# Embedding gathers run further ahead, using the still-empty upper slices of emb_t as landing space, with more gather semaphores and new waits on the Pool queue

A Trainium2 kernel in raw Bass, reviewed for correctness before it was run.

## The reference

~~~python
import numpy as np
import jax
import jax.numpy as jnp
def _softmax(x, axis=-1):
    return jax.nn.softmax(x, axis=axis)
def _gelu(x):
    return jax.nn.gelu(x, approximate=True)
def _silu(x):
    return jax.nn.silu(x)
def _sigmoid(x):
    return jax.nn.sigmoid(x)
def _layernorm(x, axis=-1, eps=1e-05):
    m = jnp.mean(x, axis=axis, keepdims=True)
    v = jnp.var(x, axis=axis, keepdims=True)
    return (x - m) / jnp.sqrt(v + eps)
def _scatter_add(tgt, idx, src, axis=0):
    return tgt.at[idx].add(src)
def _segment_sum(src, seg, n):
    return jax.ops.segment_sum(src, seg, n)
kernel_name = 'mk_dlrm_tower_d1_rec_r8_616f02'
def setup_inputs(seed: int=0):
    np.random.seed(seed)
    _w = jnp.asarray
    def _rec_inputs():
        import jax
        import jax.numpy as jnp
        _tk = jax.random.key(seed)
        dense_ctx = jax.random.normal(jax.random.fold_in(_tk, 190), (2048, 16), jnp.float32)
        ids = jnp.stack([jax.random.randint(jax.random.fold_in(_tk, 200 + f), (2048,), 0, v, jnp.int32) for f, v in enumerate([1250, 1000, 1250, 125000, 1250, 12500, 1000, 1000, 1250, 125000, 1250, 125000, 12500, 12500, 12500, 1250, 1000, 12500, 12500, 1000, 12500, 1250, 1000, 1250, 1000, 1000, 1000, 1250, 1250, 1000, 1000, 1000, 1000, 1250, 1250, 1250, 1250, 1250, 1000, 1250])], axis=1)
        tbl_0 = 0.05 * jax.random.normal(jax.random.fold_in(_tk, 500 + 0), (1250, 64), jnp.float32)
        tbl_1 = 0.05 * jax.random.normal(jax.random.fold_in(_tk, 500 + 1), (1000, 64), jnp.float32)
        tbl_2 = 0.05 * jax.random.normal(jax.random.fold_in(_tk, 500 + 2), (1250, 64), jnp.float32)
        tbl_3 = 0.05 * jax.random.normal(jax.random.fold_in(_tk, 500 + 3), (125000, 64), jnp.float32)
        tbl_4 = 0.05 * jax.random.normal(jax.random.fold_in(_tk, 500 + 4), (1250, 64), jnp.float32)
        tbl_5 = 0.05 * jax.random.normal(jax.random.fold_in(_tk, 500 + 5), (12500, 64), jnp.float32)
        tbl_6 = 0.05 * jax.random.normal(jax.random.fold_in(_tk, 500 + 6), (1000, 64), jnp.float32)
        tbl_7 = 0.05 * jax.random.normal(jax.random.fold_in(_tk, 500 + 7), (1000, 64), jnp.float32)
        tbl_8 = 0.05 * jax.random.normal(jax.random.fold_in(_tk, 500 + 8), (1250, 64), jnp.float32)
        tbl_9 = 0.05 * jax.random.normal(jax.random.fold_in(_tk, 500 + 9), (125000, 64), jnp.float32)
        tbl_10 = 0.05 * jax.random.normal(jax.random.fold_in(_tk, 500 + 10), (1250, 64), jnp.float32)
        tbl_11 = 0.05 * jax.random.normal(jax.random.fold_in(_tk, 500 + 11), (125000, 64), jnp.float32)
        tbl_12 = 0.05 * jax.random.normal(jax.random.fold_in(_tk, 500 + 12), (12500, 64), jnp.float32)
        tbl_13 = 0.05 * jax.random.normal(jax.random.fold_in(_tk, 500 + 13), (12500, 64), jnp.float32)
        tbl_14 = 0.05 * jax.random.normal(jax.random.fold_in(_tk, 500 + 14), (12500, 64), jnp.float32)
        tbl_15 = 0.05 * jax.random.normal(jax.random.fold_in(_tk, 500 + 15), (1250, 64), jnp.float32)
        tbl_16 = 0.05 * jax.random.normal(jax.random.fold_in(_tk, 500 + 16), (1000, 64), jnp.float32)
        tbl_17 = 0.05 * jax.random.normal(jax.random.fold_in(_tk, 500 + 17), (12500, 64), jnp.float32)
        tbl_18 = 0.05 * jax.random.normal(jax.random.fold_in(_tk, 500 + 18), (12500, 64), jnp.float32)
        tbl_19 = 0.05 * jax.random.normal(jax.random.fold_in(_tk, 500 + 19), (1000, 64), jnp.float32)
        tbl_20 = 0.05 * jax.random.normal(jax.random.fold_in(_tk, 500 + 20), (12500, 64), jnp.float32)
        tbl_21 = 0.05 * jax.random.normal(jax.random.fold_in(_tk, 500 + 21), (1250, 64), jnp.float32)
        tbl_22 = 0.05 * jax.random.normal(jax.random.fold_in(_tk, 500 + 22), (1000, 64), jnp.float32)
        tbl_23 = 0.05 * jax.random.normal(jax.random.fold_in(_tk, 500 + 23), (1250, 64), jnp.float32)
        tbl_24 = 0.05 * jax.random.normal(jax.random.fold_in(_tk, 500 + 24), (1000, 64), jnp.float32)
        tbl_25 = 0.05 * jax.random.normal(jax.random.fold_in(_tk, 500 + 25), (1000, 64), jnp.float32)
        tbl_26 = 0.05 * jax.random.normal(jax.random.fold_in(_tk, 500 + 26), (1000, 64), jnp.float32)
        tbl_27 = 0.05 * jax.random.normal(jax.random.fold_in(_tk, 500 + 27), (1250, 64), jnp.float32)
        tbl_28 = 0.05 * jax.random.normal(jax.random.fold_in(_tk, 500 + 28), (1250, 64), jnp.float32)
        tbl_29 = 0.05 * jax.random.normal(jax.random.fold_in(_tk, 500 + 29), (1000, 64), jnp.float32)
        tbl_30 = 0.05 * jax.random.normal(jax.random.fold_in(_tk, 500 + 30), (1000, 64), jnp.float32)
        tbl_31 = 0.05 * jax.random.normal(jax.random.fold_in(_tk, 500 + 31), (1000, 64), jnp.float32)
        tbl_32 = 0.05 * jax.random.normal(jax.random.fold_in(_tk, 500 + 32), (1000, 64), jnp.float32)
        tbl_33 = 0.05 * jax.random.normal(jax.random.fold_in(_tk, 500 + 33), (1250, 64), jnp.float32)
        tbl_34 = 0.05 * jax.random.normal(jax.random.fold_in(_tk, 500 + 34), (1250, 64), jnp.float32)
        tbl_35 = 0.05 * jax.random.normal(jax.random.fold_in(_tk, 500 + 35), (1250, 64), jnp.float32)
        tbl_36 = 0.05 * jax.random.normal(jax.random.fold_in(_tk, 500 + 36), (1250, 64), jnp.float32)
        tbl_37 = 0.05 * jax.random.normal(jax.random.fold_in(_tk, 500 + 37), (1250, 64), jnp.float32)
        tbl_38 = 0.05 * jax.random.normal(jax.random.fold_in(_tk, 500 + 38), (1000, 64), jnp.float32)
        tbl_39 = 0.05 * jax.random.normal(jax.random.fold_in(_tk, 500 + 39), (1250, 64), jnp.float32)
        _rk = jax.random.fold_in(_tk, 7)
        W_top1 = 0.0354441 * jax.random.normal(jax.random.fold_in(_tk, 801), (796, 512), jnp.float32)
        W_top2 = 0.0441942 * jax.random.normal(jax.random.fold_in(_tk, 802), (512, 256), jnp.float32)
        W_top3 = 0.0625 * jax.random.normal(jax.random.fold_in(_tk, 803), (256, 1), jnp.float32)
        b_top1 = jnp.zeros((512,), jnp.float32)
        b_top2 = jnp.zeros((256,), jnp.float32)
        return (dense_ctx, ids, tbl_0, tbl_1, tbl_2, tbl_3, tbl_4, tbl_5, tbl_6, tbl_7, tbl_8, tbl_9, tbl_10, tbl_11, tbl_12, tbl_13, tbl_14, tbl_15, tbl_16, tbl_17, tbl_18, tbl_19, tbl_20, tbl_21, tbl_22, tbl_23, tbl_24, tbl_25, tbl_26, tbl_27, tbl_28, tbl_29, tbl_30, tbl_31, tbl_32, tbl_33, tbl_34, tbl_35, tbl_36, tbl_37, tbl_38, tbl_39, W_top1, b_top1, W_top2, b_top2, W_top3)
    dense_ctx, ids, tbl_0, tbl_1, tbl_2, tbl_3, tbl_4, tbl_5, tbl_6, tbl_7, tbl_8, tbl_9, tbl_10, tbl_11, tbl_12, tbl_13, tbl_14, tbl_15, tbl_16, tbl_17, tbl_18, tbl_19, tbl_20, tbl_21, tbl_22, tbl_23, tbl_24, tbl_25, tbl_26, tbl_27, tbl_28, tbl_29, tbl_30, tbl_31, tbl_32, tbl_33, tbl_34, tbl_35, tbl_36, tbl_37, tbl_38, tbl_39, W_top1, b_top1, W_top2, b_top2, W_top3 = _rec_inputs()
    def _L0_rec_setup():
        import jax, jax.numpy as jnp
        import numpy as np
        B, N, E = (1024, 40, 64)
        P = N * (N - 1) // 2
        def _pair_indices(n):
            row, col = ([], [])
            for i in range(n - 1):
                for j in range(i + 1, n):
                    row.append(i)
                    col.append(j)
            return (np.asarray(row), np.asarray(col))
        key = jax.random.key(seed)
        k1, k2 = jax.random.split(key)
        inputs = jax.random.normal(k1, (B, N, E), dtype=jnp.float32)
        std = float(np.sqrt(2.0 / (E + E)))
        param = jax.random.normal(k2, (E, P, E), dtype=jnp.float32) * std
        return {'inputs': inputs, 'param': param}
    _L0_rec_all = _L0_rec_setup()
    _L0_rec_in = {k: v for k, v in _L0_rec_all.items() if k in ('param',)}
    del _L0_rec_all
    return {'dense_ctx': dense_ctx, 'ids': ids, 'tbl_0': tbl_0, 'tbl_1': tbl_1, 'tbl_2': tbl_2, 'tbl_3': tbl_3, 'tbl_4': tbl_4, 'tbl_5': tbl_5, 'tbl_6': tbl_6, 'tbl_7': tbl_7, 'tbl_8': tbl_8, 'tbl_9': tbl_9, 'tbl_10': tbl_10, 'tbl_11': tbl_11, 'tbl_12': tbl_12, 'tbl_13': tbl_13, 'tbl_14': tbl_14, 'tbl_15': tbl_15, 'tbl_16': tbl_16, 'tbl_17': tbl_17, 'tbl_18': tbl_18, 'tbl_19': tbl_19, 'tbl_20': tbl_20, 'tbl_21': tbl_21, 'tbl_22': tbl_22, 'tbl_23': tbl_23, 'tbl_24': tbl_24, 'tbl_25': tbl_25, 'tbl_26': tbl_26, 'tbl_27': tbl_27, 'tbl_28': tbl_28, 'tbl_29': tbl_29, 'tbl_30': tbl_30, 'tbl_31': tbl_31, 'tbl_32': tbl_32, 'tbl_33': tbl_33, 'tbl_34': tbl_34, 'tbl_35': tbl_35, 'tbl_36': tbl_36, 'tbl_37': tbl_37, 'tbl_38': tbl_38, 'tbl_39': tbl_39, 'W_top1': W_top1, 'b_top1': b_top1, 'W_top2': W_top2, 'b_top2': b_top2, 'W_top3': W_top3, 'L0_rec_param': _L0_rec_in['param']}
def reference(dense_ctx, ids, tbl_0, tbl_1, tbl_2, tbl_3, tbl_4, tbl_5, tbl_6, tbl_7, tbl_8, tbl_9, tbl_10, tbl_11, tbl_12, tbl_13, tbl_14, tbl_15, tbl_16, tbl_17, tbl_18, tbl_19, tbl_20, tbl_21, tbl_22, tbl_23, tbl_24, tbl_25, tbl_26, tbl_27, tbl_28, tbl_29, tbl_30, tbl_31, tbl_32, tbl_33, tbl_34, tbl_35, tbl_36, tbl_37, tbl_38, tbl_39, W_top1, b_top1, W_top2, b_top2, W_top3, L0_rec_param):
    import jax
    import jax.numpy as jnp
    def _L0_rec_ref(inputs, param):
        import jax, jax.numpy as jnp
        import numpy as np
        B, N, E = (1024, 40, 64)
        P = N * (N - 1) // 2
        def _pair_indices(n):
            row, col = ([], [])
            for i in range(n - 1):
                for j in range(i + 1, n):
                    row.append(i)
                    col.append(j)
            return (np.asarray(row), np.asarray(col))
        n = inputs.shape[1]
        rowidx, colidx = _pair_indices(n)
        p = inputs[:, rowidx]
        q = inputs[:, colidx]
        out = jnp.einsum('bie,fie,bif->bi', p, param, q)
        return out[:, None, :]
    e = jnp.stack([tbl_0[ids[:, 0]], tbl_1[ids[:, 1]], tbl_2[ids[:, 2]], tbl_3[ids[:, 3]], tbl_4[ids[:, 4]], tbl_5[ids[:, 5]], tbl_6[ids[:, 6]], tbl_7[ids[:, 7]], tbl_8[ids[:, 8]], tbl_9[ids[:, 9]], tbl_10[ids[:, 10]], tbl_11[ids[:, 11]], tbl_12[ids[:, 12]], tbl_13[ids[:, 13]], tbl_14[ids[:, 14]], tbl_15[ids[:, 15]], tbl_16[ids[:, 16]], tbl_17[ids[:, 17]], tbl_18[ids[:, 18]], tbl_19[ids[:, 19]], tbl_20[ids[:, 20]], tbl_21[ids[:, 21]], tbl_22[ids[:, 22]], tbl_23[ids[:, 23]], tbl_24[ids[:, 24]], tbl_25[ids[:, 25]], tbl_26[ids[:, 26]], tbl_27[ids[:, 27]], tbl_28[ids[:, 28]], tbl_29[ids[:, 29]], tbl_30[ids[:, 30]], tbl_31[ids[:, 31]], tbl_32[ids[:, 32]], tbl_33[ids[:, 33]], tbl_34[ids[:, 34]], tbl_35[ids[:, 35]], tbl_36[ids[:, 36]], tbl_37[ids[:, 37]], tbl_38[ids[:, 38]], tbl_39[ids[:, 39]]], axis=1)
    z = _L0_rec_ref(e, L0_rec_param)
    z = z.reshape(z.shape[0], -1)
    h = jnp.concatenate([z, dense_ctx], axis=1)
    h = jnp.maximum(h @ W_top1 + b_top1, 0.0)
    h = jnp.maximum(h @ W_top2 + b_top2, 0.0)
    y = h @ W_top3
    return y
_drawn_inputs = setup_inputs
def setup_inputs(seed=0):
    import zlib
    import numpy as np
    out = dict(_drawn_inputs(seed))
    spreads = {'b_top1': (0.0, 0.1), 'b_top2': (0.0, 0.1)}
    factors = {}
    for name, (base, spread) in spreads.items():
        noise = np.random.default_rng([zlib.crc32(name.encode()), seed]).standard_normal(out[name].shape)
        drawn = base * np.exp(spread * noise) if base else spread * noise
        out[name] = jnp.asarray(drawn.astype(out[name].dtype))
    for name, factor in factors.items():
        out[name] = (out[name] * factor).astype(out[name].dtype)
    return out
~~~

## The kernel before

This version passed the check below.

~~~python
from contextlib import ExitStack
import numpy as np
import concourse.bass as bass
from concourse import mybir
F32 = mybir.dt.float32
F32R = mybir.dt.float32r
I32 = mybir.dt.int32
ALU = mybir.AluOpType
ACT = mybir.ActivationFunctionType
P = 128
FIELDS = 40
E = 64
BATCH = 2048
HALVES = 2
HALF = BATCH // HALVES
BT = HALF // P
CH = 512
NCH = HALF // CH
DENSE = 16
H1, H2 = 512, 256
TILES = [(c, k) for c in range(FIELDS) for k in range((c + 1) // 2)]
PAIRS = FIELDS // 2
NT = len(TILES)
GROUP = 4
NG = NT // GROUP
SLOTS = 16
KT = -(-NT // (GROUP * SLOTS))
W_TILES = 4
NW = NT // W_TILES
NAT_SLOTS = 2
U_SLOTS = 2
PROD_SLOTS = 8
PAIR_LAG = 4
RAW_SLOTS = 2
W_SLOTS = 4
WC = W_TILES * P // 2
Q_SLOTS = 2
Q_DMAS = 2
DENSE_ROW = 104
LAST = KT - 1
DMA = 16
def pair_index(r, c):
    return r * (2 * FIELDS - 1 - r) // 2 + c - r - 1
def z_rows():
    rows = np.full((KT, P), -1)
    for i, (c, k) in enumerate(TILES):
        block, j = divmod(i, GROUP * SLOTS)
        slot, group = divmod(j, GROUP)
        for half in range(2):
            if 2 * k + half < c:
                rows[block, 32 * group + 2 * slot + half] = pair_index(2 * k + half, c)
    return rows
def build(nc, tables, ids, w_pairs, w1, b1, w2, b2, w3, dense_t, identity, shifted_ones, out):
    assert NT % GROUP == 0 and NT % W_TILES == 0 and NT % PROD_SLOTS == 0
    assert PAIRS % NAT_SLOTS == 0 and NW % W_SLOTS == 0 and NW % RAW_SLOTS == 0 and PROD_SLOTS == 2 * GROUP
    with ExitStack() as ctx:
        def sb(name, shape, dt=F32):
            return ctx.enter_context(nc.sbuf_tensor(name, shape, dt))
        def ps(name, shape):
            return ctx.enter_context(nc.psum_tensor(name, shape, F32))
        def sem(name):
            return ctx.enter_context(nc.semaphore(name))
        ids_sb = sb("ids_sb", [P, FIELDS * BT], I32)
        nat = sb("nat", [P, NAT_SLOTS, BT, 2, E])
        emb_t = sb("emb_t", [P, FIELDS // 2, HALF])
        pair_parts = sb("pair_parts", [P, 2, HALF], F32R)
        pair_hi, pair_lo = pair_parts[:, 0, :], pair_parts[:, 1, :]
        q_parts = sb("q_parts", [P, Q_SLOTS, 2, HALF], F32R)
        w_raw = sb("w_raw", [P, RAW_SLOTS, WC])
        w_hi = sb("w_hi", [P, RAW_SLOTS, WC], F32R)
        w_lo = sb("w_lo", [P, RAW_SLOTS, WC], F32R)
        w_parts = sb("w_parts", [P, W_SLOTS, W_TILES * P], F32R)
        prod = sb("prod", [P, PROD_SLOTS, HALF])
        z_t = sb("z_t", [P, KT, HALF])
        w1_sb = sb("w1_sb", [P, KT, H1])
        w2_sb = sb("w2_sb", [P, H1 // P, H2])
        w3_sb = sb("w3_sb", [P, H2 // P])
        b1_sb = sb("b1_sb", [P, H1 // P])
        b2_sb = sb("b2_sb", [P, H2 // P])
        ident = sb("ident", [P, P])
        ones = sb("ones", [P, 62])
        h1 = [prod[:, 2 * n:2 * n + 2, :].rearrange("p a (m x) -> p (a m) x", x=CH) for n in range(NCH)]
        y_row = prod[0:1, PROD_SLOTS - 1, 0:CH]
        h2 = [prod[:, 2 * NCH + n, :].rearrange("p (m x) -> p m x", x=CH) for n in range(NCH)]
        u = ps("u", [P, U_SLOTS, NCH, CH])
        e_ps = ps("e_ps", [P, HALF])
        z_ps = ps("z_ps", [P, NCH, CH])
        u_banks = u[:, :, :, :].rearrange("p s n x -> p (s n) x")
        consts_loaded = sem("consts_loaded")
        ids_loaded = sem("ids_loaded")
        mlp_weights_loaded = sem("mlp_weights_loaded")
        dense_loaded = sem("dense_loaded")
        gathered = [sem(f"gathered_{s}") for s in range(NAT_SLOTS)]
        w_raw_loaded = [sem(f"w_raw_loaded_{s}") for s in range(RAW_SLOTS)]
        slot_taken = sem("slot_taken")
        transposed = sem("transposed")
        emb_ready = sem("emb_ready")
        pair_hi_ready = sem("pair_hi_ready")
        pair_lo_ready = sem("pair_lo_ready")
        q_loaded = [sem(f"q_loaded_{s}") for s in range(Q_SLOTS)]
        w_hi_placed = sem("w_hi_placed")
        w_lo_ready = sem("w_lo_ready")
        w_lo_placed = [sem(f"w_lo_placed_{s}") for s in range(W_SLOTS)]
        u_ready = sem("u_ready")
        prod_ready = sem("prod_ready")
        summed = sem("summed")
        z_copied = sem("z_copied")
        pad_set = sem("pad_set")
        h1_ready = sem("h1_ready")
        h1_relu = sem("h1_relu")
        h2_ready = sem("h2_ready")
        h2_relu = sem("h2_relu")
        y_ready = sem("y_ready")
        y_copied = sem("y_copied")
        y_stored = sem("y_stored")
        block = ctx.enter_context(nc.Block())
        def first_tile(c):
            return sum((cc + 1) // 2 for cc in range(c))
        def next_pair(i):
            c, k = TILES[i]
            return c // 2 + 1 if k == 0 and c < FIELDS - 2 and (c == 1 or c % 2 == 0) else 0
        def pair_lo_at(i):
            found = []
            for p in range(1, PAIRS):
                start = first_tile(2 * p - 2)
                for n in range(NCH):
                    at = start + max(min(PAIR_LAG + 2 * n, p - 2), 0)
                    at -= at % 2 if at > start + 1 else 0
                    if at == i:
                        found.append((p, n))
            return found
        def q_loads(half, c):
            a_lap = PAIRS - 1 if c % 2 == 0 else PAIRS
            return half * a_lap + (c // 2 if c % 2 == 0 else c // 2 + 1)
        @block.sync
        def _(sp):
            sp.dma_start(ident[:], identity).then_inc(consts_loaded, DMA)
            sp.dma_start(ones[:], shifted_ones).then_inc(consts_loaded, DMA)
            def load_w(half, lap, j):
                sp.wait_ge(w_lo_ready, lap * NW + max(j - RAW_SLOTS + 1, 0))
                sp.dma_start(w_raw[:, j % RAW_SLOTS, :], w_pairs[j]).then_inc(w_raw_loaded[j % RAW_SLOTS], DMA)
            def place_w_lo(half, lap, j):
                sp.wait_ge(w_lo_ready, lap * NW + j + 1)
                for part in range(2):
                    sp.dma_start(w_parts[E:P, j % W_SLOTS, part * WC:part * WC + WC].bitcast(F32),
                                 w_lo[part * E:part * E + E, j % RAW_SLOTS, :].bitcast(F32)
                                 ).then_inc(w_lo_placed[j % W_SLOTS], DMA)
            def load_q(half, lap, c):
                if c == 1:
                    sp.wait_ge(pair_lo_ready, lap + 1)
                elif c % 2 == 1:
                    sp.wait_ge(u_ready, lap * NT + first_tile(c - 1))
                else:
                    sp.wait_ge(prod_ready, lap * NT + max(first_tile(c - 1), 1))
                own = slice((c % 2) * E, (c % 2) * E + E)
                for to in range(2):
                    sp.dma_start(q_parts[to * E:to * E + E, c % Q_SLOTS, :, :].bitcast(F32),
                                 pair_parts[own, :, :].bitcast(F32)).then_inc(q_loaded[c % Q_SLOTS], DMA)
            with sp.Fori(0, HALVES) as half:
                lap = half + 1
                for j in range(RAW_SLOTS):
                    load_w(half, lap, j)
                for j in range(RAW_SLOTS):
                    place_w_lo(half, lap, j)
                    load_w(half, lap, j + RAW_SLOTS)
                load_q(half, lap, 1)
                for i, (c, k) in enumerate(TILES):
                    if k == 0 and c + 1 < FIELDS:
                        load_q(half, lap, c + 1)
                    j, at = divmod(i, W_TILES)
                    if at == 2 and j + RAW_SLOTS < NW:
                        place_w_lo(half, lap, j + RAW_SLOTS)
                    if at == 2 and j + 2 * RAW_SLOTS < NW:
                        load_w(half, lap, j + 2 * RAW_SLOTS)
        @block.gpsimd
        def _(pool):
            with pool.Fori(0, HALVES) as half:
                lap = half + 1
                pool.wait_ge(transposed, lap * PAIRS)
                pool.dma_start(ids_sb[:], ids[bass.ds(half, 1)].rearrange("a p n -> (a p) n")
                               ).then_inc(ids_loaded, DMA)
                pool.wait_ge(ids_loaded, half * DMA + DMA)
                for c in range(FIELDS):
                    p = c // 2
                    slot = p % NAT_SLOTS
                    if c % 2 == 0:
                        pool.wait_ge(transposed, lap * PAIRS + max(p - NAT_SLOTS + 1, 0))
                        pool.sem_inc(slot_taken, 1)
                    for t in range(BT):
                        col = c * BT + t
                        nc.gpsimd.indirect_dma_start(
                            out=nat[:, slot, t, c % 2, :], out_offset=None, in_=tables[c],
                            in_offset=bass.IndirectOffsetOnAxis(ap=ids_sb[:, col:col + 1], axis=0),
                        ).then_inc(gathered[slot], DMA)
        @block.scalar
        def _(act):
            act.sem_inc(emb_ready, PAIRS)
            act.sem_inc(pair_hi_ready, PAIRS)
            act.sem_inc(w_hi_placed, NW)
            act.sem_inc(z_copied, KT)
            act.sem_inc(h1_relu, NCH * H1 // P)
            act.sem_inc(h2_relu, NCH * H2 // P)
            act.sem_inc(y_copied, NCH)
            act.dma_start(w1_sb[:], w1).then_inc(mlp_weights_loaded, DMA)
            act.dma_start(w2_sb[:], w2).then_inc(mlp_weights_loaded, DMA)
            act.dma_start(w3_sb[:], w3).then_inc(mlp_weights_loaded, DMA)
            act.dma_start(b1_sb[:], b1).then_inc(mlp_weights_loaded, DMA)
            act.dma_start(b2_sb[:], b2).then_inc(mlp_weights_loaded, DMA)
            act.wait_ge(pad_set, 1)
            act.wait_ge(mlp_weights_loaded, 5 * DMA)
            def copy_pair(half, lap, p):
                act.wait_ge(transposed, lap * PAIRS + p + 1)
                if p == 0:
                    act.wait_ge(prod_ready, lap * NT)
                nc.scalar.activation(emb_t[:, p, :], e_ps[:], ACT.Copy).then_inc(emb_ready, 1)
                if p >= 1:
                    for c in (2 * p - 2, 2 * p - 1):
                        if c > 0:
                            act.wait_ge(q_loaded[c % Q_SLOTS], q_loads(half, c) * Q_DMAS * DMA)
                nc.scalar.activation(pair_hi, e_ps[:], ACT.Copy).then_inc(pair_hi_ready, 1)
            def split_w(half, lap, j):
                raw = w_raw[:, j % RAW_SLOTS, :]
                act.wait_ge(w_raw_loaded[j % RAW_SLOTS], (half * (NW // RAW_SLOTS) + j // RAW_SLOTS + 1) * DMA)
                nc.scalar.activation(w_hi[:, j % RAW_SLOTS, :], raw, ACT.Copy)
                act.wait_ge(u_ready, lap * NT + max(j - W_SLOTS + 1, 0) * W_TILES)
                for part in range(2):
                    ins = nc.scalar.activation(w_parts[0:E, j % W_SLOTS, part * WC:part * WC + WC],
                                               raw[part * E:part * E + E, :], ACT.Copy)
                ins.then_inc(w_hi_placed, 1)
            def copy_z(half, lap, block_of_z):
                act.wait_ge(summed, lap * NG + min((block_of_z + 1) * SLOTS, NG))
                if block_of_z == 0:
                    act.wait_ge(h1_ready, lap * (NCH * H1 // P))
                rows = slice(0, DENSE_ROW if block_of_z == LAST else P)
                nc.scalar.activation(z_t[rows, block_of_z, :], z_ps[rows, :, :], ACT.Copy
                                     ).then_inc(z_copied, 1)
            with act.Fori(0, HALVES) as half:
                lap = half + 1
                act.dma_start(z_t[DENSE_ROW:DENSE_ROW + DENSE, LAST, :],
                              dense_t[:, bass.ds(half * HALF, HALF)]).then_inc(dense_loaded, DMA)
                for j in range(RAW_SLOTS):
                    split_w(half, lap, j)
                copy_pair(half, lap, 0)
                for i, (c, k) in enumerate(TILES):
                    if i % W_TILES == 0 and i // W_TILES + RAW_SLOTS < NW:
                        split_w(half, lap, i // W_TILES + RAW_SLOTS)
                    if next_pair(i):
                        copy_pair(half, lap, next_pair(i))
                    g, at = divmod(i, GROUP)
                    if at == 3 and g >= 1 and g % SLOTS == 0:
                        copy_z(half, lap, g // SLOTS - 1)
                copy_z(half, lap, LAST)
                for n in range(NCH):
                    for m in range(H1 // P):
                        act.wait_ge(h1_ready, lap * (NCH * H1 // P) + n * (H1 // P) + m + 1)
                        nc.scalar.activation(h1[n][:, m, :], u_banks[:, m, :], ACT.Relu, bias=b1_sb[:, m:m + 1]
                                             ).then_inc(h1_relu, 1)
                    for m in range(H2 // P):
                        act.wait_ge(h2_ready, lap * (NCH * H2 // P) + n * (H2 // P) + m + 1)
                        nc.scalar.activation(h2[n][:, m, :], e_ps[:, m * CH:m * CH + CH], ACT.Relu,
                                             bias=b2_sb[:, m:m + 1]).then_inc(h2_relu, 1)
                    act.wait_ge(y_ready, lap * NCH + n + 1)
                    nc.scalar.activation(y_row, z_ps[0:1, n, :], ACT.Copy).then_inc(y_copied, 1)
                    act.wait_ge(y_copied, lap * NCH + n + 1)
                    act.dma_start(out[:, bass.ds(half * HALF + n * CH, CH)], y_row).then_inc(y_stored, DMA)
                    act.wait_ge(y_stored, (half * NCH + n + 1) * DMA)
        @block.vector
        def _(dve):
            dve.sem_inc(pair_lo_ready, 1)
            dve.sem_inc(w_lo_ready, NW)
            dve.sem_inc(prod_ready, NT)
            nc.vector.memset(z_t[96:P, LAST, :], 0.0).then_inc(pad_set, 1)
            def lo_of_pair(half, lap, p, n):
                if n == 0:
                    dve.wait_ge(pair_hi_ready, lap * PAIRS + p + 1)
                cols = slice(n * CH, n * CH + CH)
                ins = nc.vector.tensor_tensor(pair_lo[:, cols], emb_t[:, p, cols], pair_hi[:, cols].bitcast(F32),
                                              ALU.subtract)
                if p == 0 and n == NCH - 1:
                    ins.then_inc(pair_lo_ready, 1)
            def lo_of_w(half, lap, j):
                dve.wait_ge(w_hi_placed, lap * NW + j + 1)
                if j >= RAW_SLOTS:
                    i = j - RAW_SLOTS
                    dve.wait_ge(w_lo_placed[i % W_SLOTS], (half * (NW // W_SLOTS) + i // W_SLOTS + 1) * 2 * DMA)
                nc.vector.tensor_tensor(w_lo[:, j % RAW_SLOTS, :], w_raw[:, j % RAW_SLOTS, :],
                                        w_hi[:, j % RAW_SLOTS, :].bitcast(F32), ALU.subtract
                                        ).then_inc(w_lo_ready, 1)
            with dve.Fori(0, HALVES) as half:
                lap = half + 1
                for j in range(RAW_SLOTS):
                    lo_of_w(half, lap, j)
                for n in range(NCH):
                    lo_of_pair(half, lap, 0, n)
                for i, (c, k) in enumerate(TILES):
                    for p, n in pair_lo_at(i):
                        lo_of_pair(half, lap, p, n)
                    if k == 0:
                        dve.wait_ge(emb_ready, lap * PAIRS + c // 2 + 1)
                    if i % GROUP == 0:
                        dve.wait_ge(summed, lap * NG + max(i // GROUP - 1, 0))
                    dve.wait_ge(u_ready, lap * NT + i + 1)
                    nc.vector.tensor_tensor(prod[:, i % PROD_SLOTS, :],
                                            u[:, i % U_SLOTS, :, :].rearrange("p n x -> p (n x)"),
                                            emb_t[:, k, :], ALU.mult).then_inc(prod_ready, 1)
                    if i % W_TILES == 1 and i // W_TILES + RAW_SLOTS < NW:
                        lo_of_w(half, lap, i // W_TILES + RAW_SLOTS)
        @block.tensor
        def _(pe):
            pe.sem_inc(transposed, PAIRS)
            pe.sem_inc(u_ready, NT)
            pe.sem_inc(summed, NG)
            pe.sem_inc(h1_ready, NCH * H1 // P)
            pe.sem_inc(h2_ready, NCH * H2 // P)
            pe.sem_inc(y_ready, NCH)
            pe.wait_ge(consts_loaded, 2 * DMA)
            def transpose_pair(half, lap, p):
                slot = p % NAT_SLOTS
                pe.wait_ge(gathered[slot], (half * (PAIRS // NAT_SLOTS) + p // NAT_SLOTS + 1) * (2 * BT * DMA))
                pe.wait_ge(pair_hi_ready, lap * PAIRS + p)
                if p == 0:
                    pe.wait_ge(h2_relu, lap * (NCH * H2 // P))
                for t in range(BT):
                    mm = nc.tensor.transpose(e_ps[:, t * P:t * P + P],
                                             nat[:, slot, t, :, :].rearrange("p a e -> p (a e)"), ident[:])
                mm.then_inc(transposed, 1)
            def contract(half, lap, i):
                c, k = TILES[i]
                j, at = divmod(i, W_TILES)
                if at == 0:
                    pe.wait_ge(w_hi_placed, lap * NW + j + 1)
                    pe.wait_ge(w_lo_placed[j % W_SLOTS], (half * (NW // W_SLOTS) + j // W_SLOTS + 1) * 2 * DMA)
                if k == 0:
                    pe.wait_ge(q_loaded[c % Q_SLOTS], q_loads(half, c) * Q_DMAS * DMA)
                pe.wait_ge(prod_ready, lap * NT + max(i - U_SLOTS + 1, 0))
                w = w_parts[:, j % W_SLOTS, at * P:at * P + P]
                for n in range(NCH):
                    cols = slice(n * CH, n * CH + CH)
                    nc.tensor.matmul(u[:, i % U_SLOTS, n, :], w, q_parts[:, c % Q_SLOTS, 0, cols],
                                     start=True, stop=False)
                    mm = nc.tensor.matmul(u[:, i % U_SLOTS, n, :], w, q_parts[:, c % Q_SLOTS, 1, cols],
                                          start=False, stop=True)
                mm.then_inc(u_ready, 1)
            def sum_group(half, lap, g, n):
                block_of_z, slot = divmod(g, SLOTS)
                if n == 0:
                    pe.wait_ge(prod_ready, lap * NT + GROUP * (g + 1))
                if n == 0 and slot == 0:
                    pe.wait_ge(z_copied, lap * KT + block_of_z)
                    if block_of_z == 0:
                        pe.wait_ge(y_copied, lap * NCH)
                last = slot == SLOTS - 1 or g == NG - 1
                for a in range(GROUP):
                    mm = nc.tensor.matmul(z_ps[32 * a:32 * a + 32, n, :], ones[:, 30 - 2 * slot:62 - 2 * slot],
                                          prod[:, (GROUP * g + a) % PROD_SLOTS, n * CH:n * CH + CH],
                                          start=(slot == 0), stop=last)
                if n == NCH - 1:
                    mm.then_inc(summed, 1)
            def mlp(half, lap):
                pe.wait_ge(mlp_weights_loaded, 5 * DMA)
                pe.wait_ge(z_copied, lap * KT + KT)
                pe.wait_ge(dense_loaded, half * DMA + DMA)
                pe.wait_ge(prod_ready, lap * NT + NT)
                pe.wait_ge(pair_hi_ready, lap * PAIRS + PAIRS)
                for n in range(NCH):
                    cols = slice(n * CH, n * CH + CH)
                    for m in range(H1 // P):
                        if n >= 1:
                            pe.wait_ge(h1_relu, lap * (NCH * H1 // P) + (n - 1) * (H1 // P) + m + 1)
                        for j in range(KT):
                            mm = nc.tensor.matmul(u_banks[:, m, :], w1_sb[:, j, m * P:m * P + P],
                                                  z_t[:, j, cols], start=(j == 0), stop=(j == KT - 1))
                        mm.then_inc(h1_ready, 1)
                    for m in range(H2 // P):
                        if n >= 1:
                            pe.wait_ge(h2_relu, lap * (NCH * H2 // P) + (n - 1) * (H2 // P) + m + 1)
                        for j in range(H1 // P):
                            if m == 0:
                                pe.wait_ge(h1_relu, lap * (NCH * H1 // P) + n * (H1 // P) + j + 1)
                            mm = nc.tensor.matmul(e_ps[:, m * CH:m * CH + CH], w2_sb[:, j, m * P:m * P + P],
                                                  h1[n][:, j, :], start=(j == 0), stop=(j == H1 // P - 1))
                        mm.then_inc(h2_ready, 1)
                    for j in range(H2 // P):
                        pe.wait_ge(h2_relu, lap * (NCH * H2 // P) + n * (H2 // P) + j + 1)
                        mm = nc.tensor.matmul(z_ps[0:1, n, :], w3_sb[:, j:j + 1], h2[n][:, j, :],
                                              start=(j == 0), stop=(j == H2 // P - 1))
                    mm.then_inc(y_ready, 1)
            with pe.Fori(0, HALVES) as half:
                lap = half + 1
                transpose_pair(half, lap, 0)
                for i, (c, k) in enumerate(TILES):
                    contract(half, lap, i)
                    if next_pair(i):
                        transpose_pair(half, lap, next_pair(i))
                    g, at = divmod(i, GROUP)
                    g, at = divmod(i, GROUP)
                    if at % 2 == 1 and g >= 1:
                        sum_group(half, lap, g - 1, at // 2)
                for n in range(NCH):
                    sum_group(half, lap, NG - 1, n)
                mlp(half, lap)
def kernel(**inputs):
    import concourse.bacc as bacc
    from concourse.bass_utils import run_bass_kernel_spmd
    a = {k: np.ascontiguousarray(v) for k, v in inputs.items()}
    param = np.concatenate([a["L0_rec_param"], np.zeros((E, 1, E), np.float32)], axis=1)
    order = [pair_index(2 * k + h, c) if 2 * k + h < c else -1 for c, k in TILES for h in range(2)]
    w_pairs = param[:, order, :].reshape(E, NW, 2, WC).transpose(1, 2, 0, 3).reshape(NW, P, WC)
    rows = z_rows()
    w1_ext = np.concatenate([a["W_top1"], np.zeros((1, H1), np.float32)], axis=0)
    rows[LAST, DENSE_ROW:DENSE_ROW + DENSE] = FIELDS * (FIELDS - 1) // 2 + np.arange(DENSE)
    w1 = w1_ext[rows].transpose(1, 0, 2)
    shifted_ones = np.zeros((P, 62), np.float32)
    shifted_ones[:E, 30] = shifted_ones[E:, 31] = 1.0
    arrays = {f"tbl_{c}": a[f"tbl_{c}"] for c in range(FIELDS)}
    arrays |= {
        "ids": a["ids"].reshape(HALVES, BT, P, FIELDS).transpose(0, 2, 3, 1).reshape(HALVES, P, FIELDS * BT),
        "w_pairs": w_pairs,
        "w1": w1,
        "b1": a["b_top1"].reshape(H1 // P, P).T,
        "w2": a["W_top2"].reshape(H1 // P, P, H2).transpose(1, 0, 2),
        "b2": a["b_top2"].reshape(H2 // P, P).T,
        "w3": a["W_top3"].reshape(H2 // P, P).T,
        "dense_t": a["dense_ctx"].T,
        "identity": np.eye(P, dtype=np.float32),
        "shifted_ones": shifted_ones,
    }
    nc = bacc.Bacc("TRN2", target_bir_lowering=False, num_devices=1)
    feeds, aps = {}, {}
    for name, array in arrays.items():
        array = np.ascontiguousarray(array)
        feeds[f"in_{name}"] = array
        aps[name] = nc.dram_tensor(f"in_{name}", array.shape, mybir.dt.from_np(array.dtype),
                                   kind="ExternalInput").ap()
    out = nc.dram_tensor("y", (1, BATCH), F32, kind="ExternalOutput").ap()
    tables = [aps.pop(f"tbl_{c}") for c in range(FIELDS)]
    build(nc, tables, out=out, **aps)
    r = run_bass_kernel_spmd(nc, [feeds], core_ids=[0])
    return r.results[0]["y"].reshape(BATCH, 1)
~~~

## The change

The change lets the Pool engine gather embedding rows for many field pairs before the tensor engine needs them, instead of only two pairs ahead. Pairs 0 and 1 still land in `nat`. Pairs 2 to 9 land in slices 12 to 19 of `emb_t`, which stay idle until their own transposed pairs are copied in late in the half, and pairs 10 to 19 go back to the two `nat` slots. Each of ten semaphores serves two pairs per half, and the Pool waits are rewritten so that no landing space is overwritten before its reader has finished.

~~~diff
--- before.py
+++ after.py
@@ -27,8 +27,10 @@
 KT = -(-NT // (GROUP * SLOTS))
 W_TILES = 4
 NW = NT // W_TILES
 NAT_SLOTS = 2
+AHEAD = 8
+GATHER_SEMS = NAT_SLOTS + AHEAD
 U_SLOTS = 2
 PROD_SLOTS = 8
 PAIR_LAG = 4
 RAW_SLOTS = 2
@@ -51,9 +53,9 @@
                 rows[block, 32 * group + 2 * slot + half] = pair_index(2 * k + half, c)
     return rows
 def build(nc, tables, ids, w_pairs, w1, b1, w2, b2, w3, dense_t, identity, shifted_ones, out):
     assert NT % GROUP == 0 and NT % W_TILES == 0 and NT % PROD_SLOTS == 0
-    assert PAIRS % NAT_SLOTS == 0 and NW % W_SLOTS == 0 and NW % RAW_SLOTS == 0 and PROD_SLOTS == 2 * GROUP
+    assert PAIRS == 2 * GATHER_SEMS and NW % W_SLOTS == 0 and NW % RAW_SLOTS == 0 and PROD_SLOTS == 2 * GROUP
     with ExitStack() as ctx:
         def sb(name, shape, dt=F32):
             return ctx.enter_context(nc.sbuf_tensor(name, shape, dt))
         def ps(name, shape):
@@ -89,9 +91,9 @@
         consts_loaded = sem("consts_loaded")
         ids_loaded = sem("ids_loaded")
         mlp_weights_loaded = sem("mlp_weights_loaded")
         dense_loaded = sem("dense_loaded")
-        gathered = [sem(f"gathered_{s}") for s in range(NAT_SLOTS)]
+        gathered = [sem(f"gathered_{s}") for s in range(GATHER_SEMS)]
         w_raw_loaded = [sem(f"w_raw_loaded_{s}") for s in range(RAW_SLOTS)]
         slot_taken = sem("slot_taken")
         transposed = sem("transposed")
         emb_ready = sem("emb_ready")
@@ -115,8 +117,12 @@
         y_stored = sem("y_stored")
         block = ctx.enter_context(nc.Block())
         def first_tile(c):
             return sum((cc + 1) // 2 for cc in range(c))
+        def gathered_rows(p):
+            if NAT_SLOTS <= p < GATHER_SEMS:
+                return emb_t[:, p + PAIRS - GATHER_SEMS, :].rearrange("p (t a e) -> p t a e", a=2, e=E)
+            return nat[:, p % NAT_SLOTS, :, :, :]
         def next_pair(i):
             c, k = TILES[i]
             return c // 2 + 1 if k == 0 and c < FIELDS - 2 and (c == 1 or c % 2 == 0) else 0
         def pair_lo_at(i):
@@ -179,20 +185,22 @@
                 pool.wait_ge(transposed, lap * PAIRS)
                 pool.dma_start(ids_sb[:], ids[bass.ds(half, 1)].rearrange("a p n -> (a p) n")
                                ).then_inc(ids_loaded, DMA)
                 pool.wait_ge(ids_loaded, half * DMA + DMA)
-                for c in range(FIELDS):
-                    p = c // 2
-                    slot = p % NAT_SLOTS
-                    if c % 2 == 0:
-                        pool.wait_ge(transposed, lap * PAIRS + max(p - NAT_SLOTS + 1, 0))
-                        pool.sem_inc(slot_taken, 1)
-                    for t in range(BT):
-                        col = c * BT + t
-                        nc.gpsimd.indirect_dma_start(
-                            out=nat[:, slot, t, c % 2, :], out_offset=None, in_=tables[c],
-                            in_offset=bass.IndirectOffsetOnAxis(ap=ids_sb[:, col:col + 1], axis=0),
-                        ).then_inc(gathered[slot], DMA)
+                for p in range(PAIRS):
+                    if p == NAT_SLOTS:
+                        pool.wait_ge(prod_ready, lap * NT)
+                    elif p >= GATHER_SEMS:
+                        pool.wait_ge(transposed, lap * PAIRS + max(p, GATHER_SEMS + NAT_SLOTS) - NAT_SLOTS + 1)
+                    pool.sem_inc(slot_taken, 1)
+                    rows = gathered_rows(p)
+                    for c in (2 * p, 2 * p + 1):
+                        for t in range(BT):
+                            col = c * BT + t
+                            nc.gpsimd.indirect_dma_start(
+                                out=rows[:, t, c % 2, :], out_offset=None, in_=tables[c],
+                                in_offset=bass.IndirectOffsetOnAxis(ap=ids_sb[:, col:col + 1], axis=0),
+                            ).then_inc(gathered[p % GATHER_SEMS], DMA)
         @block.scalar
         def _(act):
             act.sem_inc(emb_ready, PAIRS)
             act.sem_inc(pair_hi_ready, PAIRS)
@@ -314,16 +322,15 @@
             pe.sem_inc(h2_ready, NCH * H2 // P)
             pe.sem_inc(y_ready, NCH)
             pe.wait_ge(consts_loaded, 2 * DMA)
             def transpose_pair(half, lap, p):
-                slot = p % NAT_SLOTS
-                pe.wait_ge(gathered[slot], (half * (PAIRS // NAT_SLOTS) + p // NAT_SLOTS + 1) * (2 * BT * DMA))
+                pe.wait_ge(gathered[p % GATHER_SEMS], (half * 2 + p // GATHER_SEMS + 1) * (2 * BT * DMA))
                 pe.wait_ge(pair_hi_ready, lap * PAIRS + p)
                 if p == 0:
                     pe.wait_ge(h2_relu, lap * (NCH * H2 // P))
                 for t in range(BT):
                     mm = nc.tensor.transpose(e_ps[:, t * P:t * P + P],
-                                             nat[:, slot, t, :, :].rearrange("p a e -> p (a e)"), ident[:])
+                                             gathered_rows(p)[:, t, :, :].rearrange("p a e -> p (a e)"), ident[:])
                 mm.then_inc(transposed, 1)
             def contract(half, lap, i):
                 c, k = TILES[i]
                 j, at = divmod(i, W_TILES)
~~~

## The check

The check is the build for the chip, then a run in the instruction-level simulator with its race detector on. The run must end, and the outputs must be finite and agree with the reference within bounds. The ways it can end:

A. it passes
B. a data race: two accesses to the same memory (SBUF, PSUM or DRAM) that nothing orders, a PSUM bank conflict among them
C. a semaphore race: a wait that different increments can meet, or an increment or clear that is not ordered with a wait and can change what the wait sees
D. deadlock or hang: instructions wait on each other for ever, whether the build finds the cycle, the simulator stops, or the run times out
E. NaN or inf turns up in an output or on the way
F. wrong values: finite, but they differ from the reference by more than the check allows
G. a read of memory that was never written or still holds another tile's data, or an access out of bounds
H. the build refuses the kernel: no space, an operand or instruction that the hardware rules do not allow, or a check of the builder such as low-precision accumulation
I. the chip stops the program with an error

## The review, before the run

Constants: PAIRS = 20, NAT_SLOTS = 2, GATHER_SEMS = 10, NT = 400, BT = 8. The new assert `PAIRS == 2 * GATHER_SEMS` holds.

**Pool waits against transposes (least trust).** `transposed` starts at 20 through `pe.sem_inc(transposed, PAIRS)` and rises by one per pair. In the first half (lap = 1) it reads 20 + p + 1 once pair p has been transposed. The new wait for p >= 10 is `lap * PAIRS + max(p, GATHER_SEMS + NAT_SLOTS) - NAT_SLOTS + 1`:
- p = 10: 20 + max(10, 12) - 2 + 1 = 31, so pairs 0 to 10 must be transposed.
- p = 11: also 31.
- p = 12: 31, the right value for reuse of `nat` slot 0 after pair 10.
- p = 19: 38, also right.

The value for p = 10 asks that pair 10 be transposed before its own gather is issued.

On the PE side, `transpose_pair(10)` waits on `gathered[0]` for (0 + 1 + 1) * 256 = 512. Pair 0 gives 16 DMAs * 16 = 256, and the other 256 come only from pair 10's gathers. Those sit behind the Pool wait.

No other instruction raises `transposed`, and transposes run in order, so it stops at 30 after pair 9. Pool waits for 31 while PE waits for 512. `next_pair` places that transpose at c = 18, k = 0, so PE stops there, and the other engines stop behind it.

Slot reuse needs only 21 for p = 10 (pair 0 read) and 22 for p = 11. The `max` raises the bound for exactly the two pairs that re-enter `nat`.

**Anything that fails earlier.**
- Gathers for pairs 2 to 9 write `emb_t` slices 12 to 19. Up to the stop, ScalarE has written only slices 0 to 9, and products with c <= 18 read only k <= 8. There is no overlap.
- The p = 2 wait, `prod_ready` >= 400 in the first half, is met by `dve.sem_inc(prod_ready, NT)`. In the second half 800 would cover every product read of `emb_t`, and the DVE's in-order low-part subtractions too.
- Overwriting `emb_t[:, 12]` in `copy_pair(12)` would follow `transposed` for pair 12, hence pair 2's read. Slices 13 to 19 follow the same pattern.
- The first use of each semaphore waits for 256, which is one pair's full count. The second pair's increments come after the first pair's transpose, so no partial counts mix.
- `slot_taken` still gets 20 increments per half and nothing waits on it.

**Shapes and build.** `emb_t[:, p + 10, :]` holds 1024 floats, viewed as t = 8, a = 2, e = 64. Each gather writes [128, 64] and each transpose reads 128 contiguous floats in F32, as from `nat`. Eight more semaphores stay below the 256 on the core, of which some are reserved, and no SBUF is added. A small doubt is the subtraction on a register expression in the wait.

**Reads of unwritten bytes.** Each transpose waits for all 16 gathers of its pair, covering both fields and every t.

**DMA depth.** Up to 160 indirect DMAs can be issued before Pool waits for a transpose of the same half, rather than 32. This is a small concern, but the Pool queue reaches the blocked wait anyway.

**Numerics.** Arithmetic and PSUM accumulation are unchanged.

The cycle depends on no timing and occurs in the first half.

Chances: A 3%, B 2%, C 1%, D 90%, E 0.5%, F 0.5%, G 1%, H 1.5%, I 0.5%.

Forecast: D.

## The result

The version deadlocked.

~~~text
DeadlockException: Deadlock detected!
simulate(): machine quiescent with 7 timeline(s) still parked — deadlock:
  core 0 I-10921: parked on DeviceAcquire { device: Engine { engine: Activation, component: WAIT_STAGE }, role: OTHER, parts: DeviceParts { mask: 65535, mode: 0 } }
  core 0 I-1478: parked on SemWait { wait: SyncWait { sync_type: semaphore, id: 117, ant_name: Some("transposed"), wait_mode: sem_ge_reg, wait_value: None, wait_reg: Some("Pool_tmp_1475") }, receive_overhead_ns: 8 }
  core 0 I-2414: parked on SemWait { wait: SyncWait { sync_type: semaphore, id: 117, ant_name: Some("transposed"), wait_mode: sem_ge_reg, wait_value: None, wait_reg: Some("Activation_tmp_2411") }, receive_overhead_ns: 8 }
  core 0 I-326: parked on SemWait { wait: SyncWait { sync_type: semaphore, id: 124, ant_name: Some("w_lo_ready"), wait_mode: sem_ge_reg, wait_value: None, wait_reg: Some("SP_tmp_323") }, receive_overhead_ns: 0 }
  core 0 I-3988: parked on SemWait { wait: SyncWait { sync_type: semaphore, id: 129, ant_name: Some("u_ready"), wait_mode: sem_ge_reg, wait_value: None, wait_reg: Some("DVE_tmp_3985") }, receive_overhead_ns: 7 }
  core 0 I-3990: parked on DeviceAcquire { device: Engine { engine: DVE, component: WAIT_STAGE }, role: OTHER, parts: DeviceParts { mask: 65535, mode: 0 } }
  core 0 I-7065: parked on SemWait { wait: SyncWait { sync_type: semaphore, id: 104, ant_name: Some("gathered_0"), wait_mode: sem_ge_reg, wait_value: None, wait_reg: Some("PE_tmp_7061") }, receive_overhead_ns: 12 }
  Core 0: PE waits for PL, PL waits for PE.
  The program has branches, so an instruction said to be still to come may never run.
  Core 0: PE is stuck at I-7065 (RegisterAlu, just before kernel.py:331): gathered_0 (Sem104) is 256 and must be >= 512. PL I-985 (DMACopy, kernel.py:199) adds 16 on each pass of its loop, and PL is stuck in that loop at I-1478; 31 more instructions would add to it.
  Core 0: PL is stuck at I-1478 (EventSemaphore, just before kernel.py:199): transposed (Sem117) is 30 and must be >= 31. PE I-5944 (Matmult, kernel.py:331) adds 1 on each pass of its loop, and PE is stuck in that loop at I-7065; 19 more instructions would add to it.
  Core 0: DVE is stuck at I-3988 (TensorTensor, kernel.py:311): u_ready (Sem129) is 482 and must be >= 483. PE I-5974 (Matmult, kernel.py:348) adds 1 on each pass of its loop, and PE is stuck in that loop at I-7065; 399 more instructions would add to it.
[cut]
~~~

## The repair

A later version passed the same check. Against the failing version:

~~~diff
--- before.py
+++ after.py
@@ -190,7 +190,8 @@
                     if p == NAT_SLOTS:
                         pool.wait_ge(prod_ready, lap * NT)
                     elif p >= GATHER_SEMS:
-                        pool.wait_ge(transposed, lap * PAIRS + max(p, GATHER_SEMS + NAT_SLOTS) - NAT_SLOTS + 1)
+                        before = p - NAT_SLOTS if p >= GATHER_SEMS + NAT_SLOTS else p - GATHER_SEMS
+                        pool.wait_ge(transposed, lap * PAIRS + before + 1)
                     pool.sem_inc(slot_taken, 1)
                     rows = gathered_rows(p)
                     for c in (2 * p, 2 * p + 1):
~~~

## Why

**The fault.** It lies in the Pool wait for pairs 10 to 19:

`pool.wait_ge(transposed, lap * PAIRS + max(p, GATHER_SEMS + NAT_SLOTS) - NAT_SLOTS + 1)`

GATHER_SEMS is 10, NAT_SLOTS is 2 and PAIRS is 20. In the first half `lap` is 1, so p = 10 gives 20 + 12 - 2 + 1 = 31. `transposed` starts at 20 from `pe.sem_inc(transposed, PAIRS)` and gains one per transposed pair. A value of 31 therefore means that pairs 0 to 10 are all transposed.

**Pool in code order.** Pool issues the gathers of pairs 0 to 9, then the wait for 31, then the gathers of pair 10. The wait stands in front of those gathers.

**PE in code order.** `transpose_pair` first waits on `gathered[p % GATHER_SEMS]`, then runs the transposes, and the last of them increments `transposed`. For p = 10 the wait is on `gathered_0` for (0 + 1 + 1) * 256 = 512. Pair 0 supplied 16 gathers of 16, which is 256, and only pair 10's gathers can supply the rest.

So PE holds the transposes of pair 10 until Pool gathers pair 10, and Pool holds those gathers until the transposes of pair 10 are done. The tool prints both ends: `gathered_0 (Sem104) is 256 and must be >= 512` and `transposed (Sem117) is 30 and must be >= 31`. The 30 is 20 plus pairs 0 to 9, which places the stop in the first half.

**The other engines.** Tile index 81 is c = 18, k = 0, because `first_tile(18)` is 81. PE contracts it and then enters `transpose_pair` for pair 10. That makes 82 contracted tiles, and 400 + 82 = 482 is the printed `u_ready`. DVE waits for 483 at tile index 82. ScalarE is parked on `transposed`, which fits `copy_pair` for pair 10, though its value is not printed. SP is parked on `w_lo_ready`, which fits `place_w_lo` for group 23. DVE would feed that group only after tile index 85.

**The repair.** Its first line computes `before`, the pair that last used the landing space, and its second waits for that pair's transpose. In the first half this gives:
- For p = 10 and 11, `before` is p - 10, that is 0 and 1, because pairs 2 to 9 land in `emb_t`. The waits become 21 and 22.
- For p = 12 to 19, `before` is p - 2, and the waits stay at 31 to 38.

This cures the fault. Each gather into `nat` still waits for the transpose that last read its slot, so reuse stays protected. Every pair waited for is now one whose gathers Pool issued earlier, so this cycle cannot form. The diff holds nothing else.

Only p = 10 closed the cycle. At p = 11 the value 31 asks for pair 10, whose gathers come earlier, so that wait was merely too strict. Dropping the `max` would give 29 and 30 for these two pairs, which should also avoid the cycle with less run-ahead; not run.

**Not settled.** The tool text is cut, and the part shown does not say what the Activation instruction parked at the wait stage, I-10921, is. No timing is shown for the repaired version.

## On a chip

Yes, the kernel would hang on a chip too, because by the code each of the two semaphores needs an increment that stands behind the other's wait. The Trainium skill's page on debugging hangs lists an unsatisfiable set of semaphore waits as a cause of kernel hangs; no chip run is shown.

## The review in hindsight

The review was right in both cause and letter. The deciding step was to put real numbers into the new wait: "p = 10: 20 + max(10, 12) - 2 + 1 = 31, so pairs 0 to 10 must be transposed." It then set that beside PE's 512 on `gathered[0]` and noticed that the missing 256 "sit behind the Pool wait". The run printed the same four numbers: 30 against 31 and 256 against 512.

It also gave the values that slot reuse needs, 21 and 22, and these are the values the repair produces. It placed the stop at c = 18, k = 0, which the printed `u_ready` of 482 confirms.

Its small doubt about "the subtraction on a register expression in the wait" came to nothing, since the simulator evaluated that wait to 31. It named p = 10 for the cycle but did not add that the same value at p = 11 is only too strict; that does not change the forecast.

## What to carry to other kernels

When a producer is allowed to run further ahead, compute each reuse wait with numbers at the places where the landing space changes, not only in the steady state. Check that the wait before filling a slot names the item that last used that slot and covers every reader of it. If it names the item about to be produced, the producer waits for its own consumer, and neither can move. A lower clamp with `max` on an index can raise the bound for the first few items, so evaluate those items first.
